# Redistributing the one-time kernel-weight split between VectorE and GpSimd, with a new choice of matmul-summed and halved slots and adjusted lead and cast positions

A Trainium2 kernel in raw Bass, reviewed for correctness before it was run.

## The reference

~~~python
import numpy as np
import jax
import jax.numpy as jnp
def _softmax(x, axis=-1):
    return jax.nn.softmax(x, axis=axis)
def _gelu(x):
    return jax.nn.gelu(x, approximate=True)
def _silu(x):
    return jax.nn.silu(x)
def _sigmoid(x):
    return jax.nn.sigmoid(x)
def _layernorm(x, axis=-1, eps=1e-05):
    m = jnp.mean(x, axis=axis, keepdims=True)
    v = jnp.var(x, axis=axis, keepdims=True)
    return (x - m) / jnp.sqrt(v + eps)
def _scatter_add(tgt, idx, src, axis=0):
    return tgt.at[idx].add(src)
def _segment_sum(src, seg, n):
    return jax.ops.segment_sum(src, seg, n)
kernel_name = 'mk_dlrm_tower_d1_rec_r8_17b2c2'
def setup_inputs(seed: int=0):
    np.random.seed(seed)
    _w = jnp.asarray
    def _rec_inputs():
        import jax
        import jax.numpy as jnp
        _tk = jax.random.key(seed)
        dense_ctx = jax.random.normal(jax.random.fold_in(_tk, 190), (2048, 16), jnp.float32)
        ids = jnp.stack([jax.random.randint(jax.random.fold_in(_tk, 200 + f), (2048,), 0, v, jnp.int32) for f, v in enumerate([1000, 125000, 12500, 1250, 12500, 125000, 1000, 12500, 125000, 1000, 1000, 1250, 12500, 12500, 1250, 1000, 1250, 12500, 1250, 12500, 1000, 1000, 1000, 12500, 1250, 1250, 1250, 1000, 1250, 1000, 1000, 1000])], axis=1)
        tbl_0 = 0.05 * jax.random.normal(jax.random.fold_in(_tk, 500 + 0), (1000, 64), jnp.float32)
        tbl_1 = 0.05 * jax.random.normal(jax.random.fold_in(_tk, 500 + 1), (125000, 64), jnp.float32)
        tbl_2 = 0.05 * jax.random.normal(jax.random.fold_in(_tk, 500 + 2), (12500, 64), jnp.float32)
        tbl_3 = 0.05 * jax.random.normal(jax.random.fold_in(_tk, 500 + 3), (1250, 64), jnp.float32)
        tbl_4 = 0.05 * jax.random.normal(jax.random.fold_in(_tk, 500 + 4), (12500, 64), jnp.float32)
        tbl_5 = 0.05 * jax.random.normal(jax.random.fold_in(_tk, 500 + 5), (125000, 64), jnp.float32)
        tbl_6 = 0.05 * jax.random.normal(jax.random.fold_in(_tk, 500 + 6), (1000, 64), jnp.float32)
        tbl_7 = 0.05 * jax.random.normal(jax.random.fold_in(_tk, 500 + 7), (12500, 64), jnp.float32)
        tbl_8 = 0.05 * jax.random.normal(jax.random.fold_in(_tk, 500 + 8), (125000, 64), jnp.float32)
        tbl_9 = 0.05 * jax.random.normal(jax.random.fold_in(_tk, 500 + 9), (1000, 64), jnp.float32)
        tbl_10 = 0.05 * jax.random.normal(jax.random.fold_in(_tk, 500 + 10), (1000, 64), jnp.float32)
        tbl_11 = 0.05 * jax.random.normal(jax.random.fold_in(_tk, 500 + 11), (1250, 64), jnp.float32)
        tbl_12 = 0.05 * jax.random.normal(jax.random.fold_in(_tk, 500 + 12), (12500, 64), jnp.float32)
        tbl_13 = 0.05 * jax.random.normal(jax.random.fold_in(_tk, 500 + 13), (12500, 64), jnp.float32)
        tbl_14 = 0.05 * jax.random.normal(jax.random.fold_in(_tk, 500 + 14), (1250, 64), jnp.float32)
        tbl_15 = 0.05 * jax.random.normal(jax.random.fold_in(_tk, 500 + 15), (1000, 64), jnp.float32)
        tbl_16 = 0.05 * jax.random.normal(jax.random.fold_in(_tk, 500 + 16), (1250, 64), jnp.float32)
        tbl_17 = 0.05 * jax.random.normal(jax.random.fold_in(_tk, 500 + 17), (12500, 64), jnp.float32)
        tbl_18 = 0.05 * jax.random.normal(jax.random.fold_in(_tk, 500 + 18), (1250, 64), jnp.float32)
        tbl_19 = 0.05 * jax.random.normal(jax.random.fold_in(_tk, 500 + 19), (12500, 64), jnp.float32)
        tbl_20 = 0.05 * jax.random.normal(jax.random.fold_in(_tk, 500 + 20), (1000, 64), jnp.float32)
        tbl_21 = 0.05 * jax.random.normal(jax.random.fold_in(_tk, 500 + 21), (1000, 64), jnp.float32)
        tbl_22 = 0.05 * jax.random.normal(jax.random.fold_in(_tk, 500 + 22), (1000, 64), jnp.float32)
        tbl_23 = 0.05 * jax.random.normal(jax.random.fold_in(_tk, 500 + 23), (12500, 64), jnp.float32)
        tbl_24 = 0.05 * jax.random.normal(jax.random.fold_in(_tk, 500 + 24), (1250, 64), jnp.float32)
        tbl_25 = 0.05 * jax.random.normal(jax.random.fold_in(_tk, 500 + 25), (1250, 64), jnp.float32)
        tbl_26 = 0.05 * jax.random.normal(jax.random.fold_in(_tk, 500 + 26), (1250, 64), jnp.float32)
        tbl_27 = 0.05 * jax.random.normal(jax.random.fold_in(_tk, 500 + 27), (1000, 64), jnp.float32)
        tbl_28 = 0.05 * jax.random.normal(jax.random.fold_in(_tk, 500 + 28), (1250, 64), jnp.float32)
        tbl_29 = 0.05 * jax.random.normal(jax.random.fold_in(_tk, 500 + 29), (1000, 64), jnp.float32)
        tbl_30 = 0.05 * jax.random.normal(jax.random.fold_in(_tk, 500 + 30), (1000, 64), jnp.float32)
        tbl_31 = 0.05 * jax.random.normal(jax.random.fold_in(_tk, 500 + 31), (1000, 64), jnp.float32)
        _rk = jax.random.fold_in(_tk, 7)
        W_top1 = 0.0441942 * jax.random.normal(jax.random.fold_in(_tk, 801), (512, 512), jnp.float32)
        W_top2 = 0.0441942 * jax.random.normal(jax.random.fold_in(_tk, 802), (512, 256), jnp.float32)
        W_top3 = 0.0625 * jax.random.normal(jax.random.fold_in(_tk, 803), (256, 1), jnp.float32)
        b_top1 = jnp.zeros((512,), jnp.float32)
        b_top2 = jnp.zeros((256,), jnp.float32)
        return (dense_ctx, ids, tbl_0, tbl_1, tbl_2, tbl_3, tbl_4, tbl_5, tbl_6, tbl_7, tbl_8, tbl_9, tbl_10, tbl_11, tbl_12, tbl_13, tbl_14, tbl_15, tbl_16, tbl_17, tbl_18, tbl_19, tbl_20, tbl_21, tbl_22, tbl_23, tbl_24, tbl_25, tbl_26, tbl_27, tbl_28, tbl_29, tbl_30, tbl_31, W_top1, b_top1, W_top2, b_top2, W_top3)
    dense_ctx, ids, tbl_0, tbl_1, tbl_2, tbl_3, tbl_4, tbl_5, tbl_6, tbl_7, tbl_8, tbl_9, tbl_10, tbl_11, tbl_12, tbl_13, tbl_14, tbl_15, tbl_16, tbl_17, tbl_18, tbl_19, tbl_20, tbl_21, tbl_22, tbl_23, tbl_24, tbl_25, tbl_26, tbl_27, tbl_28, tbl_29, tbl_30, tbl_31, W_top1, b_top1, W_top2, b_top2, W_top3 = _rec_inputs()
    def _L0_rec_setup():
        import jax, jax.numpy as jnp
        import numpy as np
        B = 256
        NUM_FIELDS = 32
        EMBED = 64
        P = NUM_FIELDS * (NUM_FIELDS - 1) // 2
        _ROW, _COL = np.triu_indices(NUM_FIELDS, k=1)
        ROW_IDX = jnp.asarray(_ROW, dtype=jnp.int32)
        COL_IDX = jnp.asarray(_COL, dtype=jnp.int32)
        key = jax.random.key(seed)
        k1, k2 = jax.random.split(key)
        emb_inputs = jax.random.normal(k1, (B, NUM_FIELDS, EMBED), dtype=jnp.float32)
        fan_in = P * EMBED
        fan_out = EMBED
        std = float(np.sqrt(2.0 / (fan_in + fan_out)))
        kernel = jax.random.normal(k2, (EMBED, P, EMBED), dtype=jnp.float32) * std
        return {'emb_inputs': emb_inputs, 'kernel': kernel}
    _L0_rec_all = _L0_rec_setup()
    _L0_rec_in = {k: v for k, v in _L0_rec_all.items() if k in ('kernel',)}
    del _L0_rec_all
    return {'dense_ctx': dense_ctx, 'ids': ids, 'tbl_0': tbl_0, 'tbl_1': tbl_1, 'tbl_2': tbl_2, 'tbl_3': tbl_3, 'tbl_4': tbl_4, 'tbl_5': tbl_5, 'tbl_6': tbl_6, 'tbl_7': tbl_7, 'tbl_8': tbl_8, 'tbl_9': tbl_9, 'tbl_10': tbl_10, 'tbl_11': tbl_11, 'tbl_12': tbl_12, 'tbl_13': tbl_13, 'tbl_14': tbl_14, 'tbl_15': tbl_15, 'tbl_16': tbl_16, 'tbl_17': tbl_17, 'tbl_18': tbl_18, 'tbl_19': tbl_19, 'tbl_20': tbl_20, 'tbl_21': tbl_21, 'tbl_22': tbl_22, 'tbl_23': tbl_23, 'tbl_24': tbl_24, 'tbl_25': tbl_25, 'tbl_26': tbl_26, 'tbl_27': tbl_27, 'tbl_28': tbl_28, 'tbl_29': tbl_29, 'tbl_30': tbl_30, 'tbl_31': tbl_31, 'W_top1': W_top1, 'b_top1': b_top1, 'W_top2': W_top2, 'b_top2': b_top2, 'W_top3': W_top3, 'L0_rec_kernel': _L0_rec_in['kernel']}
def reference(dense_ctx, ids, tbl_0, tbl_1, tbl_2, tbl_3, tbl_4, tbl_5, tbl_6, tbl_7, tbl_8, tbl_9, tbl_10, tbl_11, tbl_12, tbl_13, tbl_14, tbl_15, tbl_16, tbl_17, tbl_18, tbl_19, tbl_20, tbl_21, tbl_22, tbl_23, tbl_24, tbl_25, tbl_26, tbl_27, tbl_28, tbl_29, tbl_30, tbl_31, W_top1, b_top1, W_top2, b_top2, W_top3, L0_rec_kernel):
    import jax
    import jax.numpy as jnp
    def _L0_rec_ref(emb_inputs, kernel):
        import jax, jax.numpy as jnp
        import numpy as np
        B = 256
        NUM_FIELDS = 32
        EMBED = 64
        P = NUM_FIELDS * (NUM_FIELDS - 1) // 2
        _ROW, _COL = np.triu_indices(NUM_FIELDS, k=1)
        ROW_IDX = jnp.asarray(_ROW, dtype=jnp.int32)
        COL_IDX = jnp.asarray(_COL, dtype=jnp.int32)
        p = emb_inputs[:, ROW_IDX]
        q = emb_inputs[:, COL_IDX]
        return jnp.einsum('bne,hne,bnh->bn', p, kernel, q)
    e = jnp.stack([tbl_0[ids[:, 0]], tbl_1[ids[:, 1]], tbl_2[ids[:, 2]], tbl_3[ids[:, 3]], tbl_4[ids[:, 4]], tbl_5[ids[:, 5]], tbl_6[ids[:, 6]], tbl_7[ids[:, 7]], tbl_8[ids[:, 8]], tbl_9[ids[:, 9]], tbl_10[ids[:, 10]], tbl_11[ids[:, 11]], tbl_12[ids[:, 12]], tbl_13[ids[:, 13]], tbl_14[ids[:, 14]], tbl_15[ids[:, 15]], tbl_16[ids[:, 16]], tbl_17[ids[:, 17]], tbl_18[ids[:, 18]], tbl_19[ids[:, 19]], tbl_20[ids[:, 20]], tbl_21[ids[:, 21]], tbl_22[ids[:, 22]], tbl_23[ids[:, 23]], tbl_24[ids[:, 24]], tbl_25[ids[:, 25]], tbl_26[ids[:, 26]], tbl_27[ids[:, 27]], tbl_28[ids[:, 28]], tbl_29[ids[:, 29]], tbl_30[ids[:, 30]], tbl_31[ids[:, 31]]], axis=1)
    z = _L0_rec_ref(e, L0_rec_kernel)
    z = z.reshape(z.shape[0], -1)
    h = jnp.concatenate([z, dense_ctx], axis=1)
    h = jnp.maximum(h @ W_top1 + b_top1, 0.0)
    h = jnp.maximum(h @ W_top2 + b_top2, 0.0)
    y = h @ W_top3
    return y
_drawn_inputs = setup_inputs
def setup_inputs(seed=0):
    import zlib
    import numpy as np
    out = dict(_drawn_inputs(seed))
    spreads = {'b_top1': (0.0, 0.1), 'b_top2': (0.0, 0.1)}
    factors = {'tbl_0': 8.0,
     'tbl_1': 8.0,
     'tbl_2': 8.0,
     'tbl_3': 8.0,
     'tbl_4': 8.0,
     'tbl_5': 8.0,
     'tbl_6': 8.0,
     'tbl_7': 8.0,
     'tbl_8': 8.0,
     'tbl_9': 8.0,
     'tbl_10': 8.0,
     'tbl_11': 8.0,
     'tbl_12': 8.0,
     'tbl_13': 8.0,
     'tbl_14': 8.0,
     'tbl_15': 8.0,
     'tbl_16': 8.0,
     'tbl_17': 8.0,
     'tbl_18': 8.0,
     'tbl_19': 8.0,
     'tbl_20': 8.0,
     'tbl_21': 8.0,
     'tbl_22': 8.0,
     'tbl_23': 8.0,
     'tbl_24': 8.0,
     'tbl_25': 8.0,
     'tbl_26': 8.0,
     'tbl_27': 8.0,
     'tbl_28': 8.0,
     'tbl_29': 8.0,
     'tbl_30': 8.0,
     'tbl_31': 8.0,
     'L0_rec_kernel': 8.0}
    for name, (base, spread) in spreads.items():
        noise = np.random.default_rng([zlib.crc32(name.encode()), seed]).standard_normal(out[name].shape)
        drawn = base * np.exp(spread * noise) if base else spread * noise
        out[name] = jnp.asarray(drawn.astype(out[name].dtype))
    for name, factor in factors.items():
        out[name] = (out[name] * factor).astype(out[name].dtype)
    return out
~~~

## The kernel before

This version passed the check below.

~~~python
from contextlib import ExitStack
import concourse.bass as bass
from concourse import mybir
ALU = mybir.AluOpType
ACT = mybir.ActivationFunctionType
AX_X = mybir.AxisListType.X
F32 = mybir.dt.float32
F32R = mybir.dt.float32r
I32 = mybir.dt.int32
U32 = mybir.dt.uint32
P = 128
BANK = 512
QF = 4
SLOT = 16
QUAD_LEADS = (1, 1, 1, 1, 1, 1, 1, 1)
MLP_LEADS = (1, 1, 1, 1, 1, 1, 1, 1, 1)
LOW_AFTER = (1, 2, 3, 5)
WITHIN_AT = {7: 0, 18: 2, 26: 4, 31: 6, 32: 6}
T_RING = 3
SHARED_RING = 3
SUMMED_RING = 2
ACT_PAIRS = 8
K_LEAD, K_STEP = 10, 2
K_AHEAD = 3
MLP_SLOTS = ((0, 5), (0, 10), (0, 16), (0, 22), (0, 29), (1, 5), (1, 10), (1, 16), (1, 22))
GATHER_FROM, GATHER_STEP = 0.5, 0.85
FOLD = 8
KRING = 5
def plan(fields):
    quads = fields // QF
    kinds = [(i, j) for i in range(quads) for j in range(i + 1, quads)]
    for s, i in WITHIN_AT.items():
        kinds.insert(s, (i, None))
    slots, n = [], 0
    for i, j in kinds:
        if j is None:
            quad = [QF * i, QF * i + QF]
            crossing = [(q + a, q + b) for q in quad for a in (0, 1) for b in (2, 3)]
            beside = [(q + a, q + a + 1) for q in quad for a in (0, 2)]
            last = [s for s, x in WITHIN_AT.items() if x == i]
            pairs = crossing + beside if len(last) == 1 else crossing if len(slots) == last[0] else beside
        else:
            pairs = [(QF * i + a, QF * j + b) for a in range(QF) for b in range(QF)]
        slots.append((n, pairs, i, j))
        n += len(pairs)
    assert n == fields * (fields - 1) // 2 and len(slots) % T_RING == 0
    return slots
def runs(pairs):
    out = []
    for m, (i, _) in enumerate(pairs):
        if out and out[-1][0] == i:
            out[-1][2] += 1
        else:
            out.append([i, m, 1])
    return out
def dlrm_tower(nc, dense, ids, tables, W1, b1, W2, b2, W3, KT, out):
    B, DC = dense.shape
    NF = len(tables)
    D = tables[0].shape[1]
    H1, H2 = W2.shape
    TILES = B // P
    BODIES = TILES // 2
    NP = NF * (NF - 1) // 2
    QUADS = NF // QF
    KC = W1.shape[0] // P
    M1, M2 = H1 // P, H2 // P
    PB = 2 * P
    SLOTS = plan(NF)
    NS = len(SLOTS)
    assert NP + DC == KC * P and M1 == KC and D == P // 2 and TILES % 2 == 0
    uses = [[s for s, (_, pairs, _, _) in enumerate(SLOTS) if any(i // QF == q for i, _ in pairs)] for q in range(QUADS)]
    first_use, last_use = [min(x) for x in uses], [max(x) for x in uses]
    ERING = 4
    TR_AT = {1: (0, 2), 3: (0, 3), 8: (0, 4), 14: (0, 5), 20: (0, 6), 24: (0, 7), 27: (1, 0), 31: (1, 1)}
    CAST_AT = {3: (0, 4), 8: (0, 5), 14: (0, 6), 18: (0, 7), 21: (1, 0), 24: (1, 1), 28: (1, 2), 31: (1, 3)}
    START_CAST_AT = {0: 2, 2: 3}
    for s, (ahead, q) in TR_AT.items():
        before = q + QUADS * ahead - ERING
        assert before < 0 or s >= last_use[before]
        assert s < first_use[q] + NS * ahead
    GATHERS_AT = {}
    for q in range(QUADS):
        at = min(s for s, (_, _, i, j) in enumerate(SLOTS) if q in ((i, i + 1) if j is None else (j,)))
        GATHERS_AT.setdefault(at, []).append(q)
    WHOLE = [4, 12, 20]
    HALVED = [0, 8, 16, 24, 28, 30]
    SUMMED = sorted(WHOLE + HALVED)
    SHARED = [s for s in range(NS) if s not in SUMMED]
    assert all(len(SLOTS[s][1]) == SLOT for s in SUMMED)
    assert 2 * len(SUMMED) % SUMMED_RING == 0 and 2 * len(SHARED) % SHARED_RING == 0
    STEPS = D // FOLD
    def place(u, s):
        if s in SHARED:
            return (len(SHARED) * u + SHARED.index(s)) % SHARED_RING
        return SHARED_RING + (len(SUMMED) * u + SUMMED.index(s)) % SUMMED_RING
    def by_slot(items):
        at = {}
        for s, *item in items:
            at.setdefault(s % NS, []).append((s // NS, *item))
        return at
    SUM_AT = by_slot([(k + 3, k) for k in SUMMED])
    FOLD_AT = by_slot([(k + 4, k) for k in SUMMED])
    REDUCE_AT = by_slot([(k + 1 + (k + 1 in SUMMED), k) for k in SHARED])
    PAST = 1 + max(s for at in (SUM_AT, FOLD_AT, REDUCE_AT) for s in at if any(x[0] for x in at[s]))
    MLP = [("z", 1)] + [("layer1", m) for m in range(M1)] + [("layer2", m) for m in range(M2)] + [("layer3", 0), ("z", 0)]
    BATCHES = len(MLP)
    MLP_AT = {at: batch for batch, at in enumerate(MLP_SLOTS)}
    assert len(MLP_AT) == BATCHES and not any(s in TR_AT or s in SUM_AT for _, s in MLP_AT)
    QUAD_EVAC_AT = {(s - lead) % NS: (x[0] - (s < lead), x[1]) for (s, x), lead in zip(TR_AT.items(), QUAD_LEADS)}
    MLP_EVAC_AT = {(u, s - lead): batch for ((u, s), batch), lead in zip(MLP_AT.items(), MLP_LEADS)}
    def quads_before(s):
        return sum(x <= s for x in TR_AT)
    def batches_before(u, s):
        return sum(at < (u, s) for at in MLP_AT)
    ctx = ExitStack()
    with ctx:
        def sb(name, shape, dt):
            return ctx.enter_context(nc.sbuf_tensor(name, shape, dt))
        def sem(name):
            return ctx.enter_context(nc.semaphore(name))
        kst = sb("kst", [P, NP * D], F32R)
        E = sb("E", [P, 2, NF, D], F32)
        nat = sb("nat", [P, 2, QF, 2, D], F32R)
        eA = sb("eA", [P, ERING, QF, P], F32R)
        eB = sb("eB", [P, ERING, QF, P], F32R)
        prod = sb("prod", [P, SHARED_RING + SUMMED_RING, SLOT * D], F32)
        z = sb("z", [P, 2, KC * P], F32)
        mlp = sb("mlp", [P, (KC + M1 + M2) * PB + KC * H1 + M1 * H2], F32)
        mlp_at = 0
        def part(blocks, width):
            nonlocal mlp_at
            mlp_at += blocks * width
            return mlp[:, mlp_at - blocks * width:mlp_at].rearrange("p (k c) -> p k c", k=blocks)
        zT, h1T, h2T, w1, w2 = part(KC, PB), part(M1, PB), part(M2, PB), part(KC, H1), part(M1, H2)
        raw = [mlp[0:D, r * SLOT * D:(r + 1) * SLOT * D] for r in range(KRING)]
        w3 = sb("w3", [P, M2], F32)
        b1c = sb("b1c", [P, M1], F32)
        b2c = sb("b2c", [P, M2], F32)
        identr = sb("identr", [P, P], F32R)
        ident = identr[:, :].bitcast(F32)
        ident_start = z[:, 0, 0:P]
        idx = sb("idx", [P, 2, NF], I32)
        y = sb("y", [1, PB], F32)
        T = ctx.enter_context(nc.psum_tensor("T", [P, T_RING, SLOT * D], F32))
        psE = psM = ctx.enter_context(nc.psum_tensor("psE", [P, BANK], F32))
        psZ = ctx.enter_context(nc.psum_tensor("psZ", [P, SLOT, FOLD], F32))
        idx_in = [sem(f"idx_in{u}") for u in range(2)]
        gathered = [[sem(f"gathered{u}_{q}") for q in range(QUADS)] for u in range(2)]
        dense_in = [sem(f"dense_in{u}") for u in range(2)]
        weights_in = sem("weights_in")
        k_in = [sem(f"k_in{r}") for r in range(KRING)]
        kh_done = sem("kh_done")
        k_done = sem("k_done")
        ident_0 = sem("ident_0")
        ident_1 = sem("ident_1")
        identr_done = sem("identr_done")
        cast_done = sem("cast_done")
        low_done = sem("low_done")
        e_transposed = sem("e_transposed")
        a_done = sem("a_done")
        b_done = [sem(f"b_done{r}") for r in range(ERING)]
        t_ready = sem("t_ready")
        mult_done = sem("mult_done")
        dve_reduced = sem("dve_reduced")
        act_reduced = sem("act_reduced")
        summed = sem("summed")
        folded = sem("folded")
        halved = sem("halved")
        mlp_pe = sem("mlp_pe")
        mlp_act = sem("mlp_act")
        y_out = sem("y_out")
        def share(size):
            return size - ACT_PAIRS * size // SLOT
        def k_cols(s):
            return slice(SLOTS[s][0] * D, (SLOTS[s][0] + len(SLOTS[s][1])) * D)
        def k_before(s, lead):
            upto = [min(NS, lead + K_STEP * x) for x in (s - 1, s)]
            return range(upto[0] if s else 0, upto[1])
        def bodies(eng, body):
            body(0, True, False)
            with eng.Fori(1, BODIES - 1) as b:
                body(b, False, False)
            body(BODIES - 1, False, True)
        def ordinal(b, batch):
            return (b - 1) * BATCHES + 1 + batch
        END = ordinal(BODIES, 0)
        def free_bank(i):
            return T[:, i // 2, i % 2 * BANK:(i % 2 + 1) * BANK]
        def z_read(b, u):
            return ordinal(b, BATCHES - 1) + 1 if u == 0 else ordinal(b + 1, 0) + 1
        block = ctx.enter_context(nc.Block())
        @block.sync
        def _(sp):
            def load_k(c):
                if c >= KRING:
                    sp.wait_ge(k_done, c - KRING + 1)
                sp.dma_start(raw[c % KRING][:, 0:len(SLOTS[c][1]) * D], KT[:, k_cols(c)]).then_inc(k_in[c % KRING], 16)
            def load_idx(t, u):
                sp.dma_start(idx[:, u, :], ids[bass.ts(t, P), :]).then_inc(idx_in[u], 16)
            def load_dense(t, u):
                sp.dma_start(z[:, u, NP:NP + DC], dense[bass.ts(t, P), :]).then_inc(dense_in[u], 16)
            def swap_halves(Q, r):
                sp.wait_ge(a_done, Q + 1)
                sp.dma_start(eB[0:D, r].bitcast(F32), eA[D:P, r].bitcast(F32)).then_inc(b_done[r], 16)
                sp.dma_start(eB[D:P, r].bitcast(F32), eA[0:D, r].bitcast(F32)).then_inc(b_done[r], 16)
            def store_y(b, more=0):
                sp.wait_ge(mlp_act, ordinal(b, BATCHES - 2) + 1 + more)
                sp.dma_start(out[:, bass.ts(b - 1, PB)], y[:, :]).then_inc(y_out, 16)
            load_idx(0, 0)
            for c in range(KRING):
                load_k(c)
            load_idx(1, 1)
            for c in range(KRING, K_LEAD):
                load_k(c)
            swap_halves(0, 0)
            def body(b, first, last):
                for u in range(2):
                    t = 2 * b + u
                    for s in range(NS):
                        if first and u == 0:
                            for c in k_before(s, K_LEAD + KRING):
                                if c >= K_LEAD:
                                    load_k(c)
                            if s == 0:
                                swap_halves(1, 1)
                            if s == 2:
                                load_dense(0, 0)
                                load_dense(1, 1)
                            if s == 13:
                                sp.wait_ge(k_done, NS)
                                sp.dma_start(w1[:, :, :], W1.rearrange("(k p) m -> p k m", p=P)).then_inc(weights_in, 16)
                                sp.dma_start(w2[:, :, :], W2.rearrange("(k p) m -> p k m", p=P)).then_inc(weights_in, 16)
                                sp.dma_start(w3[:, :], W3).then_inc(weights_in, 16)
                                sp.dma_start(b1c[:, :], b1).then_inc(weights_in, 16)
                                sp.dma_start(b2c[:, :], b2).then_inc(weights_in, 16)
                        if s == (12, 30)[u] and not (first and u == 0) and not (last and u == 1):
                            sp.wait_ge(mlp_pe, z_read(b - 1 + u, 1 - u))
                            load_dense(t + 1, 1 - u)
                        if s == 26 and not last:
                            sp.wait_ge(mult_done, NS * t + max(GATHERS_AT) + 1)
                            load_idx(t + 2, u)
                        if s in TR_AT:
                            ahead, q = TR_AT[s]
                            if not (last and u == 1 and ahead):
                                swap_halves(QUADS * (t + ahead) + q, q % ERING)
                        if u == 1 and s == 26 and not first:
                            store_y(b)
            bodies(sp, body)
            store_y(BODIES, 1)
            sp.wait_ge(y_out, 16 * BODIES)
        @block.gpsimd
        def _(pool):
            def gather(u, start, end):
                for f in range(start, end):
                    nc.gpsimd.indirect_dma_start(
                        out=E[:, u, f, :], out_offset=None, in_=tables[f],
                        in_offset=bass.IndirectOffsetOnAxis(ap=idx[:, u, f:f + 1].bitcast(U32), axis=0),
                    ).then_inc(gathered[u][f // QF], 16)
            def low(Q, u, q):
                pool.wait_ge(cast_done, Q + 1)
                nc.gpsimd.tensor_tensor(nat[:, q % 2, :, 1, :], E[:, u, QF * q:QF * q + QF, :],
                                        nat[:, q % 2, :, 0, :].bitcast(F32), ALU.subtract).then_inc(low_done, 1)
            nc.gpsimd.memset(ident_start, 0.0).then_inc(ident_0, 1)
            pool.wait_ge(idx_in[0], 16)
            gather(0, 0, QF)
            pool.wait_ge(ident_0, 1)
            nc.gpsimd.affine_select(out=ident_start, in_=ident_start, compare_op=ALU.not_equal, fill=1.0,
                                    base=0, pattern=[[-1, P]], channel_multiplier=1).then_inc(ident_1, 1)
            for q in range(1, QUADS):
                gather(0, QF * q, QF * q + QF)
                if q in LOW_AFTER:
                    Q = LOW_AFTER.index(q)
                    low(Q, 0, Q)
            def halve(t, u, s):
                pool.wait_ge(mult_done, NS * t + s + 1)
                x = prod[:, place(u, s), :].rearrange("p (n h) -> p n h", h=D)
                nc.gpsimd.tensor_tensor(x[:, :, 0:D // 2], x[:, :, 0:D // 2], x[:, :, D // 2:D], ALU.add).then_inc(halved, 1)
            ORDER = [(k + 1, "halve", k) for k in HALVED] + [(0, "low", (0, 3))]
            ORDER += [(at + 1, "low", which) for at, which in CAST_AT.items() if at + 1 < 28]
            ORDER += [(GATHER_FROM + GATHER_STEP * f, "gather", f) for f in range(NF)]
            ORDER.sort(key=lambda x: x[0])
            def body(b, first, last):
                for u in range(2):
                    t = 2 * b + u
                    more = not (last and u == 1)
                    if not (first and u == 0):
                        low(QUADS * t + 2, u, 2)
                    if more:
                        pool.wait_ge(idx_in[1 - u], 16 * (b + 1 + u))
                        if not (first and u == 0):
                            pool.wait_ge(mult_done, NS * t)
                    for _, what, x in ORDER:
                        if what == "low" and (more or not x[0]) and not (first and u == 0 and x == (0, 3)):
                            low(QUADS * (t + x[0]) + x[1], u ^ x[0], x[1])
                        if what == "gather" and more:
                            gather(1 - u, x, x + 1)
                        if what == "halve" and not (first and u == 0):
                            halve(t, u, x)
            bodies(pool, body)
        @block.scalar
        def _(act):
            def cast_k(cs):
                for c in cs:
                    act.wait_ge(k_in[c % KRING], 16 * (c // KRING + 1))
                    nc.scalar.activation(kst[0:D, k_cols(c)], raw[c % KRING][:, 0:len(SLOTS[c][1]) * D],
                                         ACT.Copy).then_inc(kh_done, 1)
            def cast(Q, b, u, q, start=False):
                act.wait_ge(gathered[u][q], 16 * QF * (b + 1))
                if not start:
                    act.wait_ge(e_transposed, Q - 1)
                nc.scalar.activation(nat[:, q % 2, :, 0, :], E[:, u, QF * q:QF * q + QF, :],
                                     ACT.Copy).then_inc(cast_done, 1)
            def evacuate_quad(Q, q):
                act.wait_ge(e_transposed, Q + 1)
                fields = min(QF, NF - 1 - QF * q)
                nc.scalar.activation(eA[:, q % ERING, 0:fields, :],
                                     psE[:, 0:fields * P].rearrange("p (f b) -> p f b", b=P),
                                     ACT.Copy).then_inc(a_done, 1)
            def mlp_evacuate(b, batch):
                act.wait_ge(mlp_pe, ordinal(b, batch) + 1)
                what, m = MLP[batch]
                if what == "z":
                    last = nc.scalar.activation(zT[:, :, m * P:(m + 1) * P], psM[:, :].rearrange("p (k b) -> p k b", k=KC), ACT.Copy)
                elif what == "layer1":
                    last = nc.scalar.activation(h1T[:, m, :], psM[:, 0:PB], ACT.Relu, bias=b1c[:, m:m + 1])
                elif what == "layer2":
                    last = nc.scalar.activation(h2T[:, m, :], psM[:, 0:PB], ACT.Relu, bias=b2c[:, m:m + 1])
                else:
                    last = nc.scalar.activation(y[:, :], psM[0:1, 0:PB], ACT.Copy)
                last.then_inc(mlp_act, 1)
            def reduce(t, u, s):
                n, size = SLOTS[s][0], len(SLOTS[s][1])
                act.wait_ge(mult_done, NS * t + s + 1)
                for m in range(share(size), size):
                    x = prod[:, place(u, s), m * D:(m + 1) * D]
                    last = nc.scalar.activation(x, x, ACT.Copy, accum_out=z[:, u, n + m:n + m + 1])
                last.then_inc(act_reduced, 1)
            cast_k(range(0, 5))
            cast(0, 0, 0, 0, start=True)
            cast_k(range(5, 8))
            evacuate_quad(0, 0)
            cast_k(range(8, 9))
            cast(1, 0, 0, 1, start=True)
            def body(b, first, last):
                for u in range(2):
                    t = 2 * b + u
                    more = not (last and u == 1)
                    for s in range(NS):
                        if first and u == 0:
                            cast_k(c for c in k_before(s, K_LEAD + K_AHEAD) if c >= 9)
                            if s == 0:
                                evacuate_quad(1, 1)
                            if s in START_CAST_AT:
                                cast(START_CAST_AT[s], 0, 0, START_CAST_AT[s])
                        if s in QUAD_EVAC_AT:
                            ahead, q = QUAD_EVAC_AT[s]
                            if more or not ahead:
                                evacuate_quad(QUADS * (t + ahead) + q, q)
                        if s in CAST_AT:
                            ahead, q = CAST_AT[s]
                            if more or not ahead:
                                bb, uu = (b, u) if not ahead else (b, 1) if u == 0 else (b + 1, 0)
                                cast(QUADS * (t + ahead) + q, bb, uu, q)
                        batch = MLP_EVAC_AT.get((u, s))
                        if first and batch == BATCHES - 1:
                            act.wait_ge(weights_in, 5 * 16)
                        if batch is not None and (batch == BATCHES - 1 or not first):
                            mlp_evacuate(b, batch)
                        if u == 1 and s == 31 and not first:
                            act.wait_ge(y_out, 16 * b)
                        if s == 0 and not (first):
                            act.wait_ge(mlp_pe, z_read(b - 1, u))
                        if s in SHARED:
                            reduce(t, u, s)
            bodies(act, body)
            act.wait_ge(mlp_pe, END + 2)
            nc.scalar.activation(zT[:, :, P:PB], free_bank(0).rearrange("p (k b) -> p k b", k=KC), ACT.Copy).then_inc(mlp_act, 1)
            for m in range(M1):
                last = nc.scalar.activation(h1T[:, m, 0:P], psM[:, m * P:(m + 1) * P], ACT.Relu, bias=b1c[:, m:m + 1])
            last.then_inc(mlp_act, 1)
            for m in range(M1):
                act.wait_ge(mlp_pe, END + 3 + m)
                nc.scalar.activation(h1T[:, m, P:PB], free_bank(1 + m)[:, 0:P], ACT.Relu, bias=b1c[:, m:m + 1]).then_inc(mlp_act, 1)
            for m in range(M2):
                act.wait_ge(mlp_pe, END + 3 + M1 + m)
                nc.scalar.activation(h2T[:, m, :], free_bank((5 + m) % 6)[:, 0:PB], ACT.Relu, bias=b2c[:, m:m + 1]).then_inc(mlp_act, 1)
            act.wait_ge(mlp_pe, END + 3 + M1 + M2)
            nc.scalar.activation(y[:, :], free_bank(1)[0:1, 0:PB], ACT.Copy).then_inc(mlp_act, 1)
        @block.vector
        def _(dve):
            def low_k(c):
                dve.wait_ge(kh_done, c + 1)
                nc.vector.tensor_tensor(kst[D:P, k_cols(c)], raw[c % KRING][:, 0:len(SLOTS[c][1]) * D],
                                        kst[0:D, k_cols(c)].bitcast(F32), ALU.subtract).then_inc(k_done, 1)
            def multiply(b, t, u, s, first):
                _, pairs, i, j = SLOTS[s]
                for q in GATHERS_AT.get(s, []):
                    dve.wait_ge(gathered[u][q], 16 * QF * (b + 1))
                dve.wait_ge(t_ready, NS * t + s + 1)
                early = first and u == 0
                if s in SUMMED:
                    k = SUMMED.index(s)
                    if not (early and k < SUMMED_RING):
                        dve.wait_ge(summed, len(SUMMED) * t + k - SUMMED_RING + 1)
                else:
                    k = SHARED.index(s)
                    if not (early and k < SHARED_RING):
                        before = len(SHARED) * t + k - SHARED_RING + 1
                        dve.wait_ge(act_reduced, before)
                        dve.wait_ge(dve_reduced, before)
                p, t_slot = prod[:, place(u, s), :], T[:, s % T_RING, :]
                if j is not None:
                    last = nc.vector.tensor_tensor(
                        p.rearrange("p (i x) -> p i x", i=QF), t_slot.rearrange("p (i x) -> p i x", i=QF),
                        E[:, u, QF * j:QF * j + QF, :].rearrange("p f h -> p (f h)").unsqueeze(1).broadcast_to([P, QF, QF * D]),
                        ALU.mult)
                else:
                    two = E[:, u, QF * i:QF * i + 2 * QF, :]
                    x = 0
                    if len(pairs) >= SLOT // 2:
                        x = 8 * D
                        last = nc.vector.tensor_tensor(
                            p[:, 0:x].rearrange("p (q i x) -> p q i x", q=2, i=2), t_slot[:, 0:x].rearrange("p (q i x) -> p q i x", q=2, i=2),
                            two.rearrange("p (q f) h -> p q (f h)", q=2)[:, :, 2 * D:4 * D].unsqueeze(2).broadcast_to([P, 2, 2, 2 * D]),
                            ALU.mult)
                    if len(pairs) != SLOT // 2:
                        y = x + QF * D
                        last = nc.vector.tensor_tensor(
                            p[:, x:y].rearrange("p (k h) -> p k h", k=QF), t_slot[:, x:y].rearrange("p (k h) -> p k h", k=QF),
                            two.rearrange("p (k a) h -> p k a h", a=2)[:, :, 1, :], ALU.mult)
                last.then_inc(mult_done, 1)
            def reduce(t, u, s):
                n, size = SLOTS[s][0], len(SLOTS[s][1])
                k = share(size)
                dve.wait_ge(mult_done, NS * t + s + 1)
                nc.vector.tensor_reduce(z[:, u, n:n + k], prod[:, place(u, s), 0:k * D].rearrange("p (n h) -> p n h", h=D),
                                        AX_X, ALU.add).then_inc(dve_reduced, 1)
            def fold(t, u, s):
                n, size = SLOTS[s][0], len(SLOTS[s][1])
                k = SUMMED.index(s)
                dve.wait_ge(summed, len(SUMMED) * t + k + 1)
                nc.vector.tensor_reduce(z[:, u, n:n + size], psZ[:, :, :],
                                        AX_X, ALU.add).then_inc(folded, 1)
            def after_slot(t, u, s, first, past=False):
                for back, k in FOLD_AT.get(s, []):
                    if not (first and back) and not (past and not back):
                        fold(t - back, u ^ back, k)
                for back, k in REDUCE_AT.get(s, []):
                    if not (first and back) and not (past and not back):
                        reduce(t - back, u ^ back, k)
            for c in range(3):
                low_k(c)
            dve.wait_ge(ident_1, 1)
            nc.vector.tensor_copy(identr[:, :], ident_start).then_inc(identr_done, 1)
            def body(b, first, last):
                for u in range(2):
                    t = 2 * b + u
                    for s in range(NS):
                        if first and u == 0:
                            for c in k_before(s, K_LEAD):
                                if c >= 3:
                                    low_k(c)
                        multiply(b, t, u, s, first)
                        if s == 1 and not first:
                            dve.wait_ge(mlp_pe, z_read(b - 1, u))
                        after_slot(t, u, s, first and u == 0)
            bodies(dve, body)
            for s in range(PAST):
                after_slot(TILES, 0, s, False, past=True)
        @block.tensor
        def _(pe):
            def transpose_quad(Q, q, batches=None):
                pe.wait_ge(low_done, Q + 1)
                if not (isinstance(Q, int) and Q == 0):
                    pe.wait_ge(a_done, Q)
                if batches is not None:
                    pe.wait_ge(mlp_act, batches)
                for f in range(min(QF, NF - 1 - QF * q)):
                    last = nc.tensor.transpose(psE[:, f * P:(f + 1) * P].bitcast(F32R),
                                               nat[:, q % 2, f, :, :].rearrange("p a h -> p (a h)"), identr[:, :])
                last.then_inc(e_transposed, 1)
            def products(t, s, first):
                n, pairs = SLOTS[s][0], SLOTS[s][1]
                if first:
                    pe.wait_ge(k_done, s + 1)
                for q in range(QUADS):
                    if first_use[q] == s:
                        pe.wait_ge(b_done[q % ERING], 32 * (QUADS // ERING * t + q // ERING + 1))
                if not (first and s < T_RING):
                    pe.wait_ge(mult_done, NS * t + s - T_RING + 1)
                for i, m, w in runs(pairs):
                    o = T[:, s % T_RING, m * D:(m + w) * D]
                    rhs = kst[:, (n + m) * D:(n + m + w) * D]
                    nc.tensor.matmul(o, eA[:, i // QF % ERING, i % QF, :], rhs, start=True, stop=False)
                    last = nc.tensor.matmul(o, eB[:, i // QF % ERING, i % QF, :], rhs, start=False, stop=True)
                last.then_inc(t_ready, 1)
            def sum_products(t, u, s):
                j = SUMMED.index(s)
                steps = D // FOLD
                if s in HALVED and not (isinstance(t, int) and t == 0):
                    steps //= 2
                    pe.wait_ge(halved, len(HALVED) * (t - 1) + HALVED.index(s) + 1)
                else:
                    pe.wait_ge(mult_done, NS * t + s + 1)
                if not (isinstance(t, int) and t == 0 and j == 0):
                    pe.wait_ge(folded, len(SUMMED) * t + j)
                for k in range(steps):
                    x = prod[:, place(u, s), :].rearrange("p (n h) -> p n h", h=D)[:, :, k * FOLD:(k + 1) * FOLD]
                    last = nc.tensor.matmul(psZ[:, :, :], ident, x, start=(k == 0), stop=(k == steps - 1))
                last.then_inc(summed, 1)
            def transpose_z(t, u, b, bank):
                pe.wait_ge(dve_reduced, len(SHARED) * (t + 1))
                pe.wait_ge(act_reduced, len(SHARED) * (t + 1))
                pe.wait_ge(folded, len(SUMMED) * (t + 1))
                pe.wait_ge(dense_in[u], 16 * (b + 1 if u == 0 else b))
                for k in range(KC):
                    last = nc.tensor.transpose(bank[:, k * P:(k + 1) * P], z[:, u, k * P:(k + 1) * P], ident)
                last.then_inc(mlp_pe, 1)
            def layer(o, w, src, blocks, ready=None):
                for k in range(blocks):
                    if ready is not None:
                        pe.wait_ge(mlp_act, ready + k)
                    last = nc.tensor.matmul(o, w(k), src[:, k, :], start=(k == 0), stop=(k == blocks - 1))
                last.then_inc(mlp_pe, 1)
            def mlp_batch(b, batch, quads):
                what, m = MLP[batch]
                pe.wait_ge(a_done, quads)
                if not (isinstance(b, int) and b == 0):
                    pe.wait_ge(mlp_act, ordinal(b, batch))
                if what == "z":
                    transpose_z(2 * b - m, m, b, psM)
                elif what == "layer1":
                    layer(psM[:, 0:PB], lambda k: w1[:, k, m * P:(m + 1) * P], zT, KC)
                elif what == "layer2":
                    layer(psM[:, 0:PB], lambda k: w2[:, k, m * P:(m + 1) * P], h1T, M1)
                else:
                    layer(psM[0:1, 0:PB], lambda k: w3[:, k:k + 1], h2T, M2)
            pe.wait_ge(identr_done, 1)
            transpose_quad(0, 0)
            transpose_quad(1, 1)
            def body(b, first, last):
                for u in range(2):
                    t = 2 * b + u
                    more = not (last and u == 1)
                    for s in range(NS):
                        products(t, s, first and u == 0)
                        if s in TR_AT:
                            ahead, q = TR_AT[s]
                            if more or not ahead:
                                batches = batches_before(u, s)
                                if first and batches < BATCHES:
                                    batches = None
                                else:
                                    batches = ordinal(b, batches)
                                transpose_quad(QUADS * (t + ahead) + q, q, batches)
                        for back, k in SUM_AT.get(s, []):
                            if not (first and u == 0 and back):
                                sum_products(t - back, u ^ back, k)
                        if (u, s) in MLP_AT:
                            batch = MLP_AT[u, s]
                            if first and batch == BATCHES - 1:
                                pe.wait_ge(weights_in, 5 * 16)
                            if batch == BATCHES - 1 or not first:
                                mlp_batch(b, batch, QUADS * t + 2 + quads_before(s))
            bodies(pe, body)
            def layer1_even(m):
                for k in range(KC):
                    last = nc.tensor.matmul(psM[:, m * P:(m + 1) * P], w1[:, k, m * P:(m + 1) * P], zT[:, k, 0:P],
                                            start=(k == 0), stop=(k == KC - 1))
                return last
            pe.wait_ge(mlp_act, END)
            for m in range(M1 // 2):
                layer1_even(m)
            for s in range(PAST):
                for back, k in SUM_AT.get(s, []):
                    if back:
                        sum_products(TILES - back, 1, k)
            for m in range(M1 // 2, M1):
                last = layer1_even(m)
            last.then_inc(mlp_pe, 1)
            transpose_z(TILES - 1, 1, BODIES, free_bank(0))
            pe.wait_ge(mlp_act, END + 1)
            for m in range(M1):
                layer(free_bank(1 + m)[:, 0:P], lambda k: w1[:, k, m * P:(m + 1) * P], zT[:, :, P:PB], KC)
            for m in range(M2):
                layer(free_bank((5 + m) % 6)[:, 0:PB], lambda k: w2[:, k, m * P:(m + 1) * P], h1T, M1, END + 3)
            layer(free_bank(1)[0:1, 0:PB], lambda k: w3[:, k:k + 1], h2T, M2, END + 3 + M1)
def kernel(**inputs):
    import numpy as np
    import concourse.bacc as bacc
    from concourse.bass_utils import run_bass_kernel_spmd
    nc = bacc.Bacc("TRN2", target_bir_lowering=False, num_devices=1)
    arrays = {}
    def given(name, a):
        a = np.ascontiguousarray(a)
        arrays[name] = a
        return nc.dram_tensor(name, a.shape, mybir.dt.from_np(a.dtype), kind="ExternalInput").ap()
    fields = inputs["ids"].shape[1]
    args = [given(n, inputs[n]) for n in ("dense_ctx", "ids")]
    args.append([given(f"tbl_{f}", inputs[f"tbl_{f}"]) for f in range(fields)])
    order = [i * (fields - 1) - i * (i - 1) // 2 + j - i - 1 for _, pairs, _, _ in plan(fields) for i, j in pairs]
    W1 = np.asarray(inputs["W_top1"])
    args += [given("W_top1", np.concatenate([W1[order], W1[len(order):]])), given("b_top1", np.asarray(inputs["b_top1"]).reshape(-1, P).T),
             given("W_top2", inputs["W_top2"]), given("b_top2", np.asarray(inputs["b_top2"]).reshape(-1, P).T),
             given("W_top3", np.asarray(inputs["W_top3"]).reshape(-1, P).T)]
    k = np.asarray(inputs["L0_rec_kernel"])
    args.append(given("K_T", k.transpose(2, 1, 0)[:, order].reshape(k.shape[2], -1)))
    batch = inputs["ids"].shape[0]
    out = nc.dram_tensor("y_out_dram", (1, batch), F32, kind="ExternalOutput").ap()
    dlrm_tower(nc, *args, out)
    r = run_bass_kernel_spmd(nc, [arrays], core_ids=[0])
    return r.results[0]["y_out_dram"].reshape(batch, 1)
~~~

## The change

The low halves of the last five K column blocks (slots 28 to 32) are computed on GpSimd instead of VectorE during the first tile, counted by a new semaphore `k_done_pool`. VectorE then has less start-up work, and the K lead grows by one block. The sets of slots reduced through TensorE change: slot 1 replaces slot 0, and slot 16 is summed whole instead of being halved first. The cast of quad 4 moves one slot later on ScalarE to fit the new balance.

~~~diff
--- before.py
+++ after.py
@@ -19,10 +19,11 @@
 T_RING = 3
 SHARED_RING = 3
 SUMMED_RING = 2
 ACT_PAIRS = 8
-K_LEAD, K_STEP = 10, 2
+K_LEAD, K_STEP = 11, 2
 K_AHEAD = 3
+K_GPSIMD, K_GPSIMD_AT = 28, 14.96
 MLP_SLOTS = ((0, 5), (0, 10), (0, 16), (0, 22), (0, 29), (1, 5), (1, 10), (1, 16), (1, 22))
 GATHER_FROM, GATHER_STEP = 0.5, 0.85
 FOLD = 8
 KRING = 5
@@ -71,9 +72,9 @@
     uses = [[s for s, (_, pairs, _, _) in enumerate(SLOTS) if any(i // QF == q for i, _ in pairs)] for q in range(QUADS)]
     first_use, last_use = [min(x) for x in uses], [max(x) for x in uses]
     ERING = 4
     TR_AT = {1: (0, 2), 3: (0, 3), 8: (0, 4), 14: (0, 5), 20: (0, 6), 24: (0, 7), 27: (1, 0), 31: (1, 1)}
-    CAST_AT = {3: (0, 4), 8: (0, 5), 14: (0, 6), 18: (0, 7), 21: (1, 0), 24: (1, 1), 28: (1, 2), 31: (1, 3)}
+    CAST_AT = {4: (0, 4), 8: (0, 5), 14: (0, 6), 18: (0, 7), 21: (1, 0), 24: (1, 1), 28: (1, 2), 31: (1, 3)}
     START_CAST_AT = {0: 2, 2: 3}
     for s, (ahead, q) in TR_AT.items():
         before = q + QUADS * ahead - ERING
         assert before < 0 or s >= last_use[before]
@@ -81,10 +82,10 @@
     GATHERS_AT = {}
     for q in range(QUADS):
         at = min(s for s, (_, _, i, j) in enumerate(SLOTS) if q in ((i, i + 1) if j is None else (j,)))
         GATHERS_AT.setdefault(at, []).append(q)
-    WHOLE = [4, 12, 20]
-    HALVED = [0, 8, 16, 24, 28, 30]
+    WHOLE = [4, 12, 16, 20]
+    HALVED = [1, 8, 24, 28, 30]
     SUMMED = sorted(WHOLE + HALVED)
     SHARED = [s for s in range(NS) if s not in SUMMED]
     assert all(len(SLOTS[s][1]) == SLOT for s in SUMMED)
     assert 2 * len(SUMMED) % SUMMED_RING == 0 and 2 * len(SHARED) % SHARED_RING == 0
@@ -150,8 +151,9 @@
         weights_in = sem("weights_in")
         k_in = [sem(f"k_in{r}") for r in range(KRING)]
         kh_done = sem("kh_done")
         k_done = sem("k_done")
+        k_done_pool = sem("k_done_pool")
         ident_0 = sem("ident_0")
         ident_1 = sem("ident_1")
         identr_done = sem("identr_done")
         cast_done = sem("cast_done")
@@ -192,9 +194,12 @@
         @block.sync
         def _(sp):
             def load_k(c):
                 if c >= KRING:
-                    sp.wait_ge(k_done, c - KRING + 1)
+                    if c - KRING < K_GPSIMD:
+                        sp.wait_ge(k_done, c - KRING + 1)
+                    else:
+                        sp.wait_ge(k_done_pool, c - KRING - K_GPSIMD + 1)
                 sp.dma_start(raw[c % KRING][:, 0:len(SLOTS[c][1]) * D], KT[:, k_cols(c)]).then_inc(k_in[c % KRING], 16)
             def load_idx(t, u):
                 sp.dma_start(idx[:, u, :], ids[bass.ts(t, P), :]).then_inc(idx_in[u], 16)
             def load_dense(t, u):
@@ -226,9 +231,10 @@
                             if s == 2:
                                 load_dense(0, 0)
                                 load_dense(1, 1)
                             if s == 13:
-                                sp.wait_ge(k_done, NS)
+                                sp.wait_ge(k_done, K_GPSIMD)
+                                sp.wait_ge(k_done_pool, NS - K_GPSIMD)
                                 sp.dma_start(w1[:, :, :], W1.rearrange("(k p) m -> p k m", p=P)).then_inc(weights_in, 16)
                                 sp.dma_start(w2[:, :, :], W2.rearrange("(k p) m -> p k m", p=P)).then_inc(weights_in, 16)
                                 sp.dma_start(w3[:, :], W3).then_inc(weights_in, 16)
                                 sp.dma_start(b1c[:, :], b1).then_inc(weights_in, 16)
@@ -274,11 +280,19 @@
             def halve(t, u, s):
                 pool.wait_ge(mult_done, NS * t + s + 1)
                 x = prod[:, place(u, s), :].rearrange("p (n h) -> p n h", h=D)
                 nc.gpsimd.tensor_tensor(x[:, :, 0:D // 2], x[:, :, 0:D // 2], x[:, :, D // 2:D], ALU.add).then_inc(halved, 1)
+            def low_k(quads):
+                pool.wait_ge(low_done, quads)
+                for c in range(K_GPSIMD, NS):
+                    pool.wait_ge(kh_done, c + 1)
+                    nc.gpsimd.tensor_tensor(kst[D:P, k_cols(c)], raw[c % KRING][:, 0:len(SLOTS[c][1]) * D],
+                                            kst[0:D, k_cols(c)].bitcast(F32), ALU.subtract).then_inc(k_done_pool, 1)
+                pool.wait_ge(k_done_pool, NS - K_GPSIMD)
             ORDER = [(k + 1, "halve", k) for k in HALVED] + [(0, "low", (0, 3))]
             ORDER += [(at + 1, "low", which) for at, which in CAST_AT.items() if at + 1 < 28]
             ORDER += [(GATHER_FROM + GATHER_STEP * f, "gather", f) for f in range(NF)]
+            ORDER.append((K_GPSIMD_AT, "k", None))
             ORDER.sort(key=lambda x: x[0])
             def body(b, first, last):
                 for u in range(2):
                     t = 2 * b + u
@@ -291,8 +305,10 @@
                             pool.wait_ge(mult_done, NS * t)
                     for _, what, x in ORDER:
                         if what == "low" and (more or not x[0]) and not (first and u == 0 and x == (0, 3)):
                             low(QUADS * (t + x[0]) + x[1], u ^ x[0], x[1])
+                        if what == "k" and first and u == 0:
+                            low_k(4 + sum(at + 1 < K_GPSIMD_AT for at, x in CAST_AT.items() if x[1] >= 4 and not x[0]))
                         if what == "gather" and more:
                             gather(1 - u, x, x + 1)
                         if what == "halve" and not (first and u == 0):
                             halve(t, u, x)
@@ -457,9 +473,9 @@
                     t = 2 * b + u
                     for s in range(NS):
                         if first and u == 0:
                             for c in k_before(s, K_LEAD):
-                                if c >= 3:
+                                if 3 <= c < K_GPSIMD:
                                     low_k(c)
                         multiply(b, t, u, s, first)
                         if s == 1 and not first:
                             dve.wait_ge(mlp_pe, z_read(b - 1, u))
@@ -481,9 +497,12 @@
                 last.then_inc(e_transposed, 1)
             def products(t, s, first):
                 n, pairs = SLOTS[s][0], SLOTS[s][1]
                 if first:
-                    pe.wait_ge(k_done, s + 1)
+                    if s < K_GPSIMD:
+                        pe.wait_ge(k_done, s + 1)
+                    else:
+                        pe.wait_ge(k_done_pool, s - K_GPSIMD + 1)
                 for q in range(QUADS):
                     if first_use[q] == s:
                         pe.wait_ge(b_done[q % ERING], 32 * (QUADS // ERING * t + q // ERING + 1))
                 if not (first and s < T_RING):
~~~

## The check

The check is the build for the chip, then a run in the instruction-level simulator with its race detector on. The run must end, and the outputs must be finite and agree with the reference within bounds. The ways it can end:

A. it passes
B. a data race: two accesses to the same memory (SBUF, PSUM or DRAM) that nothing orders, a PSUM bank conflict among them
C. a semaphore race: a wait that different increments can meet, or an increment or clear that is not ordered with a wait and can change what the wait sees
D. deadlock or hang: instructions wait on each other for ever, whether the build finds the cycle, the simulator stops, or the run times out
E. NaN or inf turns up in an output or on the way
F. wrong values: finite, but they differ from the reference by more than the check allows
G. a read of memory that was never written or still holds another tile's data, or an access out of bounds
H. the build refuses the kernel: no space, an operand or instruction that the hardware rules do not allow, or a check of the builder such as low-precision accumulation
I. the chip stops the program with an error

## The review, before the run

The plan has NS = 33 slots. SUMMED becomes [1,4,8,12,16,20,24,28,30], still 9, and SHARED still has 24. Every SUMMED slot is a 16-pair crossing. `SUM_AT` falls on 4,7,11,15,19,23,27,31,0, which misses MLP slots 5,10,16,22,29. All asserts hold.

**K ring, first tile (most new code).**
- VectorE at slot s handles blocks up to 10+2s and stops at 27 in slot 9, so `k_done` ends at exactly 28.
- ScalarE casts up to 13+2s, and SP loads up to 15+2s.
- ScalarE at s needs the load of 13+2s. That load needs `k_done` ≥ 9+2s, which VectorE reaches before its multiply in slot s-1. VectorE at s needs `kh_done` ≥ 11+2s, and ScalarE has given 12+2s after slot s-1. No cycle.
- `load_k(10)`, now ahead of `swap_halves(0, 0)`, needs `k_done` ≥ 6. That depends on casts 0–5 and the identity, not on the swap.
- `load_k(32)` waits `k_done` ≥ 28, which is the reader of raw[2] for block 27. The `k_done_pool` branch in `load_k` is never taken.

**GpSimd `low_k`.**
- Position 14.96 follows gather 17 (14.95) and precedes low(0,6) at 15.
- The wait `pool.wait_ge(low_done, quads)` uses 4+2 = 6. Lows 0–3 in the prelude and quads 4 and 5 at positions 5 and 9 give exactly 6.
- `kh_done` reaches 33 at ScalarE slot 10. ScalarE gets there without needing anything behind `low_k`: quad 4's evacuation needs only low 4, and quad 6's cast comes at slot 14.
- `k_done_pool` gets five increments, all from GpSimd. TensorE waits 1..5 at slots 28..32, and SP waits 5.

**Reuse of `mlp`.** w1 and w2 overlay raw[2..4]; zT and h1T overlay raw[0] and raw[1]. SP waits for both counters before the weight DMAs. The first zT write on ScalarE follows `act.wait_ge(weights_in, 5 * 16)`, so the GpSimd reads of raw[0] and raw[1] are ordered too.

**Slot 0 now SHARED.**
- ScalarE writes z[:, u, 8:16] at slot 0, after `act.wait_ge(mlp_pe, z_read(b - 1, u))`. VectorE's share is reduced at slot 2, after its own wait at slot 1.
- In the first tile these columns hold `ident_start`. `mult_done` ≥ 1 follows `t_ready`, which follows TensorE's `identr_done` wait, so the copy has read them.
- ScalarE's slot-0 reduce sits behind evacuation of quad 8t+2. That needs TensorE slot 1, which needs the previous tile's slot 31 multiplied. Multiply 5 is the first that needs this reduce.

**Summed ring.** Multiply 1 waits for slot 28's sum, multiply 4 for slot 30's, and multiply 8 for slot 1's (TensorE slot 4). Each comes earlier. `halved` counts 5 per tile from tile 1 in order 1,8,24,28,30, matching `len(HALVED) * (t - 1)`. Slot 16 waits on `mult_done`. psZ alternates through `folded` and `summed`; the last fold still falls at slot 1, so PAST stays 2.

**Cast 4 at slot 4.** It waits for `e_transposed` ≥ 8t+3 (TensorE slot 1). It precedes the MLP evacuation in the same ScalarE slot, and the low at 5 feeds TensorE slot 8. The psE/psM handshakes are untouched.

**Numerics and operands.** The arithmetic is the same fp32 subtract into F32R, an output type GpSimd already writes in `low`. All operands are in SBUF, and both inputs start at partition 0.

The least trusted place is `low_k`'s partition shift on GpSimd, inputs 0–63 to outputs 64–127. The Trainium skill's "GPSIMD Engine Reference" says consecutive Pool instructions do not synchronise the cores. Here no `low_k` reads anything another Pool instruction wrote, and waits fence the group on both sides. A refusal of the shift by the build is the remaining doubt.

Chances: A 87%, B 3%, C 1%, D 3%, E 0.5%, F 1.5%, G 0.5%, H 3%, I 0.5%.

Forecast: A

## The result

The version passed the check.

## An earlier try

An earlier version of this change failed with a data race:

~~~text
RaceCondition: Serialization hazard (Pool instruction with Q7 core 4 writing SBUF partitions 64-79 then Pool instruction with Q7 core 0 writing SBUF partitions 64-79): the earlier instruction is Pool instruction #55 and engine Pool is only synchronized with Pool instructions through #50 when the current instruction issues; two Q7 cores both reading, or both writing, the same 16 SBUF partitions at the same time can corrupt data and hang the Pool engine (seen on trn2 hardware). Make the Pool engine wait for the earlier instruction's completion before it issues the current one.
Earlier instruction:
I-534 :  PL TensorTensor wait:S[cast_done]>=6 out=[dt.float32r@nat_set+576:[[1024, 128], [128, 4], [1, 64]]] in=[dt.float32@E_set+1280:[[4096, 128], [1, 256]], dt.float32@nat_set+512:[[1024, 128], [128, 4], [1, 64]]] op=AluOpType.subtract  update:S[low_done]++1
Current instruction:
I-557 :  PL TensorTensor wait:S[kh_done]>=29 out=[dt.float32r@kst_set+2059520:[[31744, 64], [1, 1024]]] in=[dt.float32@mlp_set+3072:[[5632, 64], [1, 1024]], dt.float32@kst_set+27904:[[31744, 64], [1, 1024]]] op=AluOpType.subtract  update:S[k_done_pool]++1
~~~

From that version to this one:

~~~diff
--- before.py
+++ after.py
@@ -22,7 +22,7 @@
 ACT_PAIRS = 8
 K_LEAD, K_STEP = 11, 2
 K_AHEAD = 3
-K_GPSIMD, K_GPSIMD_AT = 28, 14.9
+K_GPSIMD, K_GPSIMD_AT = 28, 14.96
 MLP_SLOTS = ((0, 5), (0, 10), (0, 16), (0, 22), (0, 29), (1, 5), (1, 10), (1, 16), (1, 22))
 GATHER_FROM, GATHER_STEP = 0.5, 0.85
 FOLD = 8
@@ -195,7 +195,10 @@
         def _(sp):
             def load_k(c):
                 if c >= KRING:
-                    sp.wait_ge(k_done, c - KRING + 1)
+                    if c - KRING < K_GPSIMD:
+                        sp.wait_ge(k_done, c - KRING + 1)
+                    else:
+                        sp.wait_ge(k_done_pool, c - KRING - K_GPSIMD + 1)
                 sp.dma_start(raw[c % KRING][:, 0:len(SLOTS[c][1]) * D], KT[:, k_cols(c)]).then_inc(k_in[c % KRING], 16)
             def load_idx(t, u):
                 sp.dma_start(idx[:, u, :], ids[bass.ts(t, P), :]).then_inc(idx_in[u], 16)
@@ -278,11 +281,13 @@
                 pool.wait_ge(mult_done, NS * t + s + 1)
                 x = prod[:, place(u, s), :].rearrange("p (n h) -> p n h", h=D)
                 nc.gpsimd.tensor_tensor(x[:, :, 0:D // 2], x[:, :, 0:D // 2], x[:, :, D // 2:D], ALU.add).then_inc(halved, 1)
-            def low_k():
+            def low_k(quads):
+                pool.wait_ge(low_done, quads)
                 for c in range(K_GPSIMD, NS):
                     pool.wait_ge(kh_done, c + 1)
                     nc.gpsimd.tensor_tensor(kst[D:P, k_cols(c)], raw[c % KRING][:, 0:len(SLOTS[c][1]) * D],
                                             kst[0:D, k_cols(c)].bitcast(F32), ALU.subtract).then_inc(k_done_pool, 1)
+                pool.wait_ge(k_done_pool, NS - K_GPSIMD)
             ORDER = [(k + 1, "halve", k) for k in HALVED] + [(0, "low", (0, 3))]
             ORDER += [(at + 1, "low", which) for at, which in CAST_AT.items() if at + 1 < 28]
             ORDER += [(GATHER_FROM + GATHER_STEP * f, "gather", f) for f in range(NF)]
@@ -302,7 +307,7 @@
                         if what == "low" and (more or not x[0]) and not (first and u == 0 and x == (0, 3)):
                             low(QUADS * (t + x[0]) + x[1], u ^ x[0], x[1])
                         if what == "k" and first and u == 0:
-                            low_k()
+                            low_k(4 + sum(at + 1 < K_GPSIMD_AT for at, x in CAST_AT.items() if x[1] >= 4 and not x[0]))
                         if what == "gather" and more:
                             gather(1 - u, x, x + 1)
                         if what == "halve" and not (first and u == 0):
~~~

## Which parts matter

Each of these was run through the same check:

- the change without its part at lines 461 to 485 (from `if c >= 3:`) of the kernel before: failed with a data race ("RaceCondition: Single-core race (core 0) / WRITE(kst) without proper synchronization with prior op WRITE(kst) which is DVE instruction #47, but this WRITE is only synchronized with DVE instructions through #40. / Prior Instruction I-3095 : DVE TensorTensor wait:S[kh_done]>=29 out=[dt.float32r@kst_set+2059520:[[31744, 64], [1, 1024]]] in=[dt.float32@mlp_set+3072:[[5632, 64], [1, 1024]], dt.float32@kst_set+27904:[[31744, 64], [1, 1024]]] op=AluOpType.subtract  update:S[k_done]++1")

## Why

The riskiest piece is `low_k` on GpSimd. It reads partitions 0–63 (`raw`, `kst[0:D]`) and writes partitions 64–127 (`kst[D:P]`). The tool text of the earlier try says which core does the writing: "Q7 core 0 writing SBUF partitions 64-79". The ordinary `low` covers all 128 partitions, so there core 4 writes 64–79. The two instructions write different tensors (`nat`, `kst`) and share no byte. The hazard reported here is two cores writing the same 16 partitions at once; the message names two cores both reading them as well.

**Before the group.** The earlier try had no fence and failed at `low` with `cast_done>=6` (Q = 5) followed by block 28 (`kh_done>=29`). This version adds `pool.wait_ge(low_done, quads)`. The number must be exact. The prelude's `LOW_AFTER` issues lows 0–3. Casts at 4 and 8 put lows 4 and 5 at positions 5 and 9, before 14.96; the cast at 14 puts low 6 at 15, after it. So `quads` is 4 + 2 = 6. A 5 would let low 5 still be running; a 7 would wait for an instruction that stands later in the same Pool stream, and hang (neither run). Moving `K_GPSIMD_AT` from 14.9 to 14.96 only puts gather 17 (14.95) ahead of the group and orders nothing.

**After the group.** `pool.wait_ge(k_done_pool, NS - K_GPSIMD)` waits for all five increments before low 6, which is again 128 partitions wide. Nothing else would order that pair: low 6 waits for cast 6, which needs `e_transposed` ≥ 5, given at TensorE slot 8, while TensorE first looks at `k_done_pool` in slot 28, and what SP issues after its own wait on it is first needed at TensorE slot 26 (quad 5's swap). Leaving out only this wait was not run. Within the group every block has the same partition mapping, so the same core writes the same partitions each time.

**One writer per block.** VectorE must drop blocks 28–32: `if 3 <= c < K_GPSIMD`. With the old line `if c >= 3` the run failed with "WRITE(kst) without proper synchronization with prior op WRITE(kst)". The VectorE instruction shown there, `kh_done>=29`, has the same output, `kst_set+2059520`, as the Pool instruction of the earlier try.

**Consumers.** VectorE now leaves `k_done` at 28. TensorE turns to `k_done_pool` at slot 28 with waits 1 to 5. A kept `k_done, s + 1` would ask for 29 and never be met (not run).

**The raw ring.** `K_GPSIMD` = 28 = NS − KRING. Block 32's load waits for block 27, VectorE's last, with `k_done` ≥ 28. No load therefore waits on GpSimd, and the `else` branch in `load_k` is never taken. Blocks 28–32 fill the five raw buffers, which the `mlp` tensor overlays with zT, h1T, h2T, w1 and w2. SP waits for both counters before the weight DMAs, and ScalarE's first zT write follows `weights_in`. Without `sp.wait_ge(k_done_pool, NS - K_GPSIMD)`, nothing would hold the w1 and w2 writes behind GpSimd's reads (not run).

**Slot sets.** SUMMED stays at 9 and SHARED at 24, so both ring asserts hold. HALVED falls to 5, and the `halved` count uses `len(HALVED)`. Slot 0 is now SHARED: ScalarE's writes to its z columns follow the wait on `z_read(b - 1, u)` at slot 0, and VectorE's reduce comes after slot 2, behind its own wait at slot 1. In the first tile those columns are part of `ident_start`, but the copy to `identr` has read it before TensorE can start.

The pass covers the whole change. The slot sets, the K lead and the cast position were not run separately, and no run tests either fence alone. Nothing printed shows whether the change is faster.

## On a chip

The tool message says the two-core write hazard was seen on trn2 hardware, so the fences matter there as well. That core 0 writes partitions 64–79 for a shifted operand rests on that message alone, and no chip run is shown for the shifted subtract or its float32r output on GpSimd.

## The review in hindsight

The forecast was right, and the review named `low_k`'s partition shift as the place to trust least. What decided it was the count "Lows 0–3 in the prelude and quads 4 and 5 at positions 5 and 9 give exactly 6", together with "waits fence the group on both sides".

One real flaw is in the reasoning. The review first cleared the place because "no `low_k` reads anything another Pool instruction wrote". That is the stale-read rule, and it holds equally for the earlier try, which failed. The hazard there is two cores writing the same partitions, in different tensors. The fences are what this version has against that hazard, but the review did not say what they are against. It also did not show that low 6 has no other order behind the group, which is what makes the trailing wait count.

Its remaining doubt, a build refusal of the shift, did not come true; the earlier try already shows such an instruction reaching the race detector.

## What to carry to other kernels

When a GpSimd instruction writes other partitions than it reads, work out which Q7 core reads and which writes each group of 16 partitions and compare with the Pool instructions before and after it, even when they touch different tensors. The Trainium skill's "GPSIMD Engine Reference" says program order does not hold the cores together, so put a completion wait on each side of the group, and check that its count takes in every conflicting instruction issued before the wait and none issued after it. When part of a loop moves to another engine, also remove those trips from the old engine, and change every wait on the old counter that covers them: to the new counter, or to both counters where it also covers trips that stay.
